# A change to a kernel

A Trainium2 kernel in raw Bass. Each change is traced through the code before it is run; then its result is given, and at the end why.

## The inputs

The reference program's inputs, by name, type and shape:

~~~text
x: float32 [6250, 128]
src: int32 [200000]
dst: int32 [200000]
edge_type_32: int32 [200000]
edge_weight: float32 [200000]
edge_weight1: float32 [200000, 1]
L0_gnn_W1: float32 [128, 256]
L0_gnn_b1: float32 [128]
L0_gnn_W2: float32 [128, 256]
L0_gnn_b2: float32 [128]
L1_gnn_weight: float32 [8, 128, 128]
L1_gnn_w_comp: float32 [32, 8]
L1_gnn_bias_param: float32 [128]
~~~

## The kernel

This version passes the check below. Parts that the changes do not touch are left out, as marked.

~~~python
import numpy as np
import concourse.bass as bass
from concourse import mybir
from contextlib import ExitStack
P = 128
N, E, D = 6250, 200000, 128
RELS, BASES = 32, 8
NBLK = -(-N // P)
NPAD = NBLK * P
NFULL = N // P
NREST = N - NFULL * P
HI = NPAD // P
TBLK = 13
TILES = 1568
# ... lines 15 to 23 left out
BATCH = 16
RING1 = 32
BY_ACT = 8
BY_POOL = 5
ON_DVE = BATCH - BY_POOL
ROW_GROUPS = [range(0, 5), range(5, 11), range(11, 18), range(18, 25)]
BY_SIGN = ROW_GROUPS[2][0]
SPAN = 8
STEP_TILES = 10
UNIT_TILES = 5
PARTS_OF_STEP = [(0, UNIT_TILES), (UNIT_TILES, STEP_TILES)]
HELD_UNITS = 7
HELD = HELD_UNITS * UNIT_TILES
BASIS = BASES * SPAN
REGION = 398
CLASSES = 7
CLASS_BLOCKS = NBLK // CLASSES
CLASS_TILES = 60
PER = 4
ROUNDS_SORTED = CLASS_TILES // PER
# ... lines 44 to 46 left out
WIDE = 42
WIDE_BASIS = BASES * WIDE
STEPS = (TILES - REGION) // STEP_TILES
RING_BLOCKS = 4
RING_NODES = RING_BLOCKS * P
RING_G = RING_NODES + SPAN
RING_S = RING_NODES + WIDE
# ... lines 54 to 59 left out
CHUNKS = []
for first, sizes, bank0 in PASSES:
    at = first
# ... lines 63 to 71 left out
OUT_CHUNKS = [(at, min(OUT_BLOCKS, NBLK - at)) for at in range(0, NBLK, OUT_BLOCKS)]
BLOCK_TILES = E // N
LATEST = 20
EARLIEST = LATEST + 2 * STEP_TILES - 2
NODES_SORTED = REGION * P * N // E
# ... lines 77 to 83 stand in the diff
    return max(AHEAD_S * r - EARLY_S, 0) // P
def group_of(i):
    return i % CLASSES * ROUNDS_SORTED + i // CLASSES
def ended_in(b):
    if b == NBLK - 1:
        return STEPS - 1
    return -(-(BLOCK_TILES * (b + 1) + LATEST - REGION) // STEP_TILES) - 1
EVENTS = [(ended_in(b), "gathered", b) for b in range(FIRST_G, NBLK)]
# ... lines 92 to 98 left out
def consumed(n):
    step, ring, b = EVENTS[n]
    return "kept" if in_both(b) and ring == "gathered" else "joined" if in_both(b) else "rectified"
def reused(n):
    step, ring, b = EVENTS[n]
    return b + RING_BLOCKS <= (NBLK - 1 if ring == "gathered" else LAST_S)
def wraps(n):
    step, ring, b = EVENTS[n]
# ... lines 107 to 109 left out
def events_to(step, what):
    return len([n for n, event in enumerate(EVENTS) if event[0] <= step and what(n)])
CHUNK_DONE = [max(EVENTS[n][0] for n in range(len(EVENTS)) if EVENTS[n][2] // OUT_BLOCKS == c) + 1 for c in range(len(OUT_CHUNKS))]
OUT_ORDER = sorted(range(len(OUT_CHUNKS)), key=lambda c: (CHUNK_DONE[c], c))
OUT_AT = []
for c in OUT_ORDER:
    OUT_AT.append(max(CHUNK_DONE[c], OUT_AT[-1] + 3 if OUT_AT and CHUNK_DONE[c] < STEPS - 2 else CHUNK_DONE[c]))
BLOCK_ORDER = [n for n in range(len(EVENTS)) if consumed(n) != "kept"]
def rectified_through(c):
    return len([n for n in BLOCK_ORDER if n <= max(m for m in BLOCK_ORDER if EVENTS[m][2] // OUT_BLOCKS == c)])
UNITS = []
for step in range(STEPS):
    if step == 0:
        UNITS.append((0, "turn", 0))
    UNITS.append((step, "tile", 0))
    if step < GROUPS:
        UNITS += [(step, "wide", i) for i in range(PER)]
# ... lines 127 to 132 stand in the diff
    return 2 * k + min(k, TYPED)
def scatter_after(t):
    return FIRST_SCATTER + t * 8 // 11
def rows_until(half):
    return sum(PARTS_OF_STEP[n % 2][1] - PARTS_OF_STEP[n % 2][0] for n in range(half % HELD_UNITS, half + 1, HELD_UNITS))
# ... lines 138 to 141 left out
def wraps_to(step, ring):
    return events_to(step, lambda n: EVENTS[n][1] == ring and wraps(n))
# ... lines 144 to 156 left out
RING = 16
# ... lines 158 to 161 left out
def regular(nc, flag, x, src, dst, etype, w, w1, lin1, b1, lin2, b2, Wrel, wcomp, brel, out):
    with ExitStack() as ctx:
        def sb(name, shape, dt=F32):
            return ctx.enter_context(nc.sbuf_tensor(name, shape, dt))
        def sem(name):
            return nc.alloc_semaphore(name=name)
# ... lines 168 to 182 left out
        ident = sb("ident", [P, P])
# ... lines 184 to 246 left out
        G = cut(0, HELD * D).rearrange("p (t c) -> p t c", c=D)
        C = [cut(4480 + j * STEP_TILES * BASIS, STEP_TILES * BASIS).rearrange("p (t b j) -> p t b j", b=BASES, j=SPAN) for j in range(2)]
        SUMS_S = cut(6272, BASES * RING_S).rearrange("p (b n) -> p b n", n=RING_S)
        SUMS_G = XT[:, 0:BASES * RING_G].rearrange("p (b n) -> p b n", n=RING_G)
        C2 = [cut(10880 + j * PER * WIDE_BASIS, PER * WIDE_BASIS).rearrange("p (t b j) -> p t b j", b=BASES, j=WIDE) for j in range(2)]
        HALF_ST2 = CLASS_BLOCKS * PER * P // 2
        ST2 = [h1_flat[:, j * HALF_ST2:(j + 1) * HALF_ST2].bitcast(BF16).rearrange("p (k e) -> p k e", e=PER * P) for j in range(2)]
        GT = [unused[:, j * 512:(j + 1) * 512] for j in range(2)]
        G2 = [cut(17280 + j * PER * D, PER * D).rearrange("p (t c) -> p t c", c=D) for j in range(2)]
        HR2 = [h1_flat[:, 3584 + j * 512:4096 + j * 512] for j in range(2)]
        HY2 = [h1_flat[:, 4608 + j * 512:5120 + j * 512] for j in range(2)]
# ... lines 258 to 263 left out
        PLACE2 = XT[:, 4944:4944 + PER * WIDE].rearrange("p (t j) -> p t j", j=WIDE)
# ... lines 265 to 287 left out
        def bank(b, n=512, off=0):
            return PS[:, b * 512 + off:b * 512 + off + n]
# ... lines 290 to 350 left out
        s_y = sem("residual_added")
# ... lines 352 to 366 left out
        s_coefc = sem("coefficients_copied")
        s_place = sem("places_scaled")
        s_c = sem("matrix_made")
        s_gath = [sem(f"nodes_gathered{j}") for j in range(HELD_UNITS)]
        s_u = sem("basis_sums_made")
        s_turned = sem("sources_turned_copied")
        s_bp = sem("blocks_multiplied")
        s_addg = sem("gathered_sums_added")
        s_adds = sem("sorted_sums_added")
        s_freed = sem("ring_blocks_zeroed")
        s_kept = sem("gathered_parts_kept")
# ... lines 378 to 384 stand in the diff
        s_r4 = sem("region_records_made")
        s_memb = sem("members_marked")
        s_tot = sem("class_totals_made")
        s_totc = sem("class_totals_copied")
# ... lines 389 to 406 left out
        def tiles_of(t, first, parts, n):
            return bass.AP(t.tensor, first, [[P, parts], [1, n]])
        def blocks_of(t, first, n):
            return bass.AP(t.tensor, first, [[P, P], [P * P, 12], [1, n]])
# ... lines 411 to 421 left out
        def messages_of(c):
            if OUT_CHUNKS[c][0] > LAST_S:
                return HR2[c % 2]
            return HR_MIXED if sum(OUT_CHUNKS[c]) > LAST_S + 1 else HR_SORTED
        def ring_block(ring, b):
            at = b % RING_BLOCKS * P
            return (SUMS_G if ring == "gathered" else SUMS_S)[:, :, at:at + P]
# ... lines 429 to 435 stand in the diff
        def _(sp):
            NATDi, NATD2i = NATD.bitcast(I32), NATD2.bitcast(I32)
            def natural(to, t, loaded):
                sp.dma_start(to[:, 0:12, :], blocks_of(t, 0, P)).then_inc(loaded, 16)
# ... lines 440 to 493 left out
            def types_spread(s):
# ... lines 495 to 501 left out
                if s < GROUPS:
                    first = group_of(s) * PER * P
                    for c in range(PER):
                        sp.dma_start(ETB2[s % 2][c * RELS:(c + 1) * RELS, :], bass.AP(srel_d.tensor, first + c * P, [[0, RELS], [1, P]])).then_inc(s_etb2[s % 2], 16)
# ... lines 506 to 516 left out
            def stored(m):
                at, nb = OUT_CHUNKS[OUT_ORDER[m]]
                sp.wait_ge(s_ln, len(CHUNKS) + m + 1)
                if at + nb <= NFULL:
                    sp.dma_start(rows(out, at, nb), HY2[m % 2][:, 0:nb * P].rearrange("p (b c) -> p b c", c=D)).then_inc(s_out[m % 2], 16)
                else:
                    sp.dma_start(out[NFULL * P:N, :], HY2[m % 2][0:NREST, 0:D]).then_inc(s_out[m % 2], 16)
# ... lines 524 to 531 left out
            def residual_loaded(m):
                at, nb = OUT_CHUNKS[OUT_ORDER[m]]
# ... lines 534 to 539 left out
                sp.dma_start(in_blocks(HY2[m % 2], nb), rows(x1_d, at, nb)).then_inc(s_resid[m % 2], 16)
            kept = loaded = 0
            for s in range(2, STEPS):
                while OUT_AT[kept] + 6 <= s:
                    stored(kept)
                    kept += 1
                while loaded < len(OUT_ORDER) and OUT_AT[loaded] <= s and loaded < kept + 2:
# ... lines 547 to 559 left out
        def _(pool):
# ... lines 561 to 567 left out
            nc.gpsimd.memset(ident[:], 1.0).then_inc(s_ident, 1)
# ... lines 569 to 631 left out
            kept = 0
# ... lines 633 to 652 left out
            for t in range(REGION, TILES):
                step, j = divmod(t - REGION, STEP_TILES)
                n, i = 2 * step + j // UNIT_TILES, j % UNIT_TILES
                if i == 0 and n >= HELD_UNITS:
                    half = n - HELD_UNITS
                    pool.wait_ge(s_u, UNIT[half // 2, "tile", half % 2] + 1)
                pool.indirect_dma_start(G[:, n % HELD_UNITS * UNIT_TILES + i, :], None, x1_d,
                                        bass.IndirectOffsetOnAxis(ap=SRC[:, t:t + 1], axis=0)).then_inc(s_gath[n % HELD_UNITS], 16)
        @block.scalar
        def _(act):
            act.wait_ge(s_heads, TBLK)
            for b in range(4):
                n = min(512, TBLK * P - b * 512)
                nc.scalar.activation(HEADS[:, b * 512:b * 512 + n], bank(b, n), ACT.Copy).then_inc(s_headc, 1)
            act.wait_ge(s_natw, 48)
            nc.scalar.activation(REC_of[:, 2, :], NATW.rearrange("p k c -> p (k c)"), ACT.Copy).then_inc(s_recw, 1)
# ... lines 669 to 677 left out
            for area in (NATS, NATE[:, 0:TYPED, :]):
                nc.scalar.activation(area, area.bitcast(I32), ACT.Copy).then_inc(s_natf, 1)
            act.wait_ge(s_wt, 1)
            nc.scalar.activation(WT_sb[:].rearrange("p a b -> p (a b)"), bank(7), ACT.Copy).then_inc(s_wtc, 1)
            def copied(k):
                n = windows_in(k)
                act.wait_ge(s_kt, k + 1)
                for j, t in enumerate((K1T, K2T, WWT)):
                    nc.scalar.activation(t[:, k * P:k * P + n], bank(6 + k % 2, n, j * P), ACT.Copy).then_inc(s_ktc, 1)
            def tiles(k):
                n = min(P, TILES - k * P)
                act.wait_ge(s_nt, k + 1)
                for j, t in ((0, SRC), (2, ET), (3, NORM)):
# ... lines 691 to 693 left out
                    nc.scalar.activation(t[:, k * P:k * P + m], bank(5, m, j * P), ACT.Copy).then_inc(s_ntc, 1)
            def weighted(n, q):
                if q == 0:
                    act.wait_ge(s_hot, n + 1)
                for i in (range(0, 4), range(4, BY_ACT))[q]:
                    v, r = n * BATCH + i, n % 2 * BATCH + i
                    nc.scalar.activation(S1[:, r, :], S1[:, r, :], ACT.Copy, scale=WWT[:, v:v + 1]).then_inc(s_wa, 1)
# ... lines 701 to 703 left out
            for k in range(WBLK):
                if k + 1 < WBLK:
                    copied(k + 1)
                for i in range(windows_in(k) // GROUP):
# ... lines 708 to 714 left out
                    nc.scalar.activation(ST[0:M1, n % 3, q * GROUP * P:(q + 1) * GROUP * P],
                                         PS[0:M1, q * GROUP * P:(q + 1) * GROUP * P], ACT.Copy).then_inc(s_ev, 1)
                    if i == 4 and k < TBLK:
                        tiles(k)
            def x_copied(c):
                n = min(4, NBLK - 4 * c) * P
                act.wait_ge(s_xt, c + 1)
                nc.scalar.activation(XT[:, c * 512:c * 512 + n], bank(7, n), ACT.Copy).then_inc(s_xtc, 1)
            for a, t in enumerate((SRC, LOC, ET, NORM)):
# ... lines 724 to 728 left out
                nc.scalar.activation(R4[:, :, a], t[:, 0:REGION], ACT.Copy).then_inc(s_r4, 1)
# ... lines 730 to 732 left out
            for h in PARTS:
                n = min(P, REGION - h * P)
                nc.scalar.activation(TOTALS[0:n, :, h], bank(7, CLASSES, 256 + h * CLASSES)[0:n, :], ACT.Copy).then_inc(s_totc, 1)
            for c, (at, nb, b) in enumerate(CHUNKS):
# ... lines 737 to 742 left out
                nc.scalar.activation(H1[:, at:at + nb, :].rearrange("p a b -> p (a b)"), bank(b, n), ACT.Copy).then_inc(s_h1, 1)
            def sorted_copied():
                act.wait_ge(s_tab2, 1)
                n = GROUPS * PER
                for t, at in ((LOC2, bank(7, n)), (NORM2, bank(0, n))):
                    nc.scalar.activation(t, at.rearrange("p (c q) -> p q c", c=PER), ACT.Copy).then_inc(s_sortcp, 1)
# ... lines 749 to 766 left out
            def applied(c):
# ... lines 768 to 770 left out
                for j in range(nb):
                    made = made_in(c)[:, j * P:(j + 1) * P]
                    last = nc.scalar.activation(made, made, ACT.Identity, scale=st[:, h, 4, j:j + 1], bias=st[:, h, 5, j:j + 1])
                last.then_inc(s_ln, 1)
            def halved(c):
                at, nb, b = CHUNKS[c]
                act.wait_ge(s_ln, c + 1)
                nc.scalar.activation(XS[:, at:at + nb, 0, :], in_blocks(made_in(c), nb), ACT.Copy).then_inc(s_high, 1)
                act.wait_ge(s_left, c + 1)
                nc.scalar.activation(XS[:, at:at + nb, 1, :], in_blocks(left_in(c), nb), ACT.Copy).then_inc(s_mid, 1)
# ... lines 781 to 801 left out
            def coefficients_copied(s):
# ... lines 803 to 807 left out
                nc.scalar.activation(COEF[s % 2][:, 0:n], bank(7, n), ACT.Copy).then_inc(s_coefc, 1)
            def sources_copied(i):
                act.wait_ge(s_gs, i + 1)
                if i >= 2:
                    act.wait_ge(s_u, UNIT[i - 2, "turn", 0] + 1)
                nc.scalar.activation(GT[i % 2], bank(2), ACT.Copy).then_inc(s_gc, 1)
            def turned_copied(i):
                n = UNIT[i, "turn", 0]
# ... lines 816 to 822 stand in the diff
                if consumed(n) == "kept":
                    nc.scalar.activation(kept_part(b), product_at(), ACT.Copy).then_inc(s_kept, 1)
                else:
# ... lines 826 to 832 stand in the diff
                        nc.scalar.activation(to, kept_part(b), ACT.Relu, bias=bcol[:, 1:2]).then_inc(s_act, 1)
                    else:
                        nc.scalar.activation(to, product_at(), ACT.Relu, bias=bcol[:, 1:2]).then_inc(s_act, 1)
                if reused(n):
                    width = P + (SPAN if ring == "gathered" else WIDE) * wraps(n)
                    at = b % RING_BLOCKS * P
                    sums = (SUMS_G if ring == "gathered" else SUMS_S)[:, :, at:at + width]
                    nc.scalar.activation(sums, zero[:, 0:1].unsqueeze(2).to_broadcast([P, BASES, width]), ACT.Copy).then_inc(s_freed, 1)
            def rooted(m):
                at, nb = OUT_CHUNKS[OUT_ORDER[m]]
# ... lines 843 to 851 left out
            for s in range(OUT_AT[-1] + 3):
# ... lines 853 to 856 left out
                for m in range(len(OUT_ORDER)):
                    if OUT_AT[m] == s - 1:
# ... lines 859 to 861 left out
                if s + 2 < STEPS:
# ... lines 863 to 866 left out
        def _(pe):
# ... lines 868 to 873 left out
            nc.tensor.matmul(bank(4, P), ident[:], iota[:], start=True, stop=True).then_inc(s_num, 1)
            pe.wait_ge(s_small, N_SMALL)
            for j in range(4):
                last = nc.tensor.transpose(bank(7, P, j * P), wtmp[:, j, :], ident[:])
# ... lines 878 to 880 left out
            def keys_transposed(k):
# ... lines 882 to 884 left out
                for j, a in enumerate((KEY[:, k % 2, :], GR[:, k % 3, 1, :], GR[:, k % 3, 2, :])):
                    last = nc.tensor.transpose(bank(6 + k % 2, P, j * P), a, ident[:])
                last.then_inc(s_kt, 1)
            def tiles_transposed(k):
# ... lines 889 to 891 left out
                for j, t in enumerate((NATS[:, k, :], NATD[:, k, 0:P], NATE[:, k, :], NATN[:, k, :])):
                    if j == 2 and k >= TYPED:
                        continue
                    last = nc.tensor.transpose(bank(5, P, j * P), t, ident[:])
# ... lines 896 to 922 left out
            def x_transposed(c):
# ... lines 924 to 929 left out
                for j in range(min(4, NBLK - 4 * c)):
                    last = nc.tensor.transpose(bank(7, P, j * P), X[:, 4 * c + j, :], ident[:])
# ... lines 932 to 942 left out
            def linear(l, c):
# ... lines 944 to 947 left out
                if l:
# ... lines 949 to 954 left out
                    elif to == 7 and c:
# ... lines 956 to 958 left out
            def turned(l, c):
# ... lines 960 to 964 left out
                for j in range(nb):
                    last = nc.tensor.transpose(bank(b, P, j * P), HR[c % 2][:, j * P:(j + 1) * P] if l else XT[:, cols(at + j, 1)], ident[:])
# ... lines 967 to 986 left out
            def sorted_transposed():
                pe.wait_ge(s_locn, 1)
                pe.wait_ge(s_sorted, 16)
                pe.wait_ge(s_y, PASS_CHUNKS[3][0])
                few = ident[0:GROUPS, 0:GROUPS]
# ... lines 992 to 996 left out
            for l in range(2):
                for p, (at, sizes, bank0) in enumerate(PASSES):
                    before = (l, p - 1) if p else (l - 1, 3)
                    for k in range(NBLK):
                        n = (l * 4 + p) * NBLK + k
                        pe.wait_ge(s_ld[n % 4], 16 * (n // 4 + 1))
                        if k == 0 and l * 4 + p >= 2:
# ... lines 1004 to 1006 left out
                            else:
                                pe.wait_ge(s_y, done - len(CHUNKS))
# ... lines 1009 to 1026 left out
                        if before[0] >= 0:
                            todo = list(PASS_CHUNKS[before[1]])
                            if before[0] == 0 and k % 4 == 1 and k // 4 < len(todo):
                                weight_sums(todo[k // 4])
                            if k % 4 == 0 and 1 <= k // 4 <= len(todo):
                                linear(before[0], todo[k // 4 - 1])
                            if k % 4 == 3 and 1 <= k // 4 <= len(todo):
                                turned(before[0], todo[k // 4 - 1])
            final = list(PASS_CHUNKS[3])
            linear(1, final[0])
            for c in final:
                if c + 1 in final:
                    linear(1, c + 1)
                turned(1, c)
            def coefficients(s):
# ... lines 1042 to 1047 stand in the diff
                for q in range(-(-STEP_TILES // 4)):
                    k = min(4, STEP_TILES - 4 * q)
                    last = nc.tensor.matmul(bank(7, k * BASES, q * 4 * BASES), RELT[s % 2][0:k * RELS, q * P:(q + 1) * P],
                                            wcd[0:k * RELS, 0:k, :].rearrange("p a b -> p (a b)"), start=True, stop=True)
                last.then_inc(s_coef, 1)
            def sources(i, part):
# ... lines 1054 to 1057 left out
                first = group_of(i) // ROUNDS_SORTED * CLASS_BLOCKS
                begin, end = SOURCE_PARTS[part]
                pe.wait_ge(s_low, CHUNK_OF[first + end - 1] + 1)
                for j in range(begin, end):
                    for a, rows_part in enumerate((XS[:, first + j, 0, :], XS[:, first + j, 1, :], LOW[:, first + j, :])):
                        last = nc.tensor.matmul(bank(2), rows_part, ST2[i % 2][:, j, :],
                                                start=(j == 0 and a == 0), stop=(j == CLASS_BLOCKS - 1 and a == 2))
# ... lines 1065 to 1078 stand in the diff
                half = 2 * s + i
                pe.wait_ge(s_c, half + 1)
# ... lines 1081 to 1087 stand in the diff
                n = UNIT[i, "turn", 0]
# ... lines 1089 to 1113 stand in the diff
            def result_transposed(m):
# ... lines 1115 to 1124 stand in the diff
            coefficients(1)
            for i in range(2):
                for part in range(len(SOURCE_PARTS)):
                    sources(i, part)
# ... lines 1129 to 1131 left out
            for s in range(OUT_AT[-1] + 1):
                if s < STEPS:
# ... lines 1134 to 1146 left out
                if s < STEPS:
# ... lines 1148 to 1150 left out
                if s + 2 < STEPS:
# ... lines 1152 to 1154 left out
                for m in range(len(OUT_ORDER)):
                    if OUT_AT[m] == s:
                        result_transposed(m)
        @block.vector
        def _(dve):
# ... lines 1160 to 1171 left out
            for k in range(TBLK):
                nc.vector.tensor_scalar(DIAG[:, k, :], ident[:], hc[:, k:k + 1], None, ALU.mult).then_inc(s_diag, 1)
# ... lines 1174 to 1184 left out
            link(nc.vector.tensor_copy(ident_h[:], ident[:]))
# ... lines 1186 to 1207 left out
            def violations():
# ... lines 1209 to 1214 left out
                link(nc.vector.tensor_scalar(JUNK[:, 0:2 * TBLK], JUNK[:, 0:2 * TBLK], float(SPAN), None, ALU.is_ge))
                link(nc.vector.scalar_tensor_tensor(JUNK[:, 0:TBLK], NATD[:, :, P - 1], float(N), JUNK[:, 0:TBLK], ALU.is_lt, ALU.mult))
                link(nc.vector.tensor_reduce(bad[:, 2:3], JUNK[:, 0:2 * TBLK], AX, ALU.add))
                for col, later, first, end, extra in ((3, LATEST, FIRST_G, NBLK - 1, 0), (4, EARLIEST, FIRST_G, NBLK - RING_BLOCKS, (RING_BLOCKS - 1) * P - SPAN)):
                    n, at = end - first, BLOCK_TILES * (first + 1) + later
                    heads = HEADS[:, at:at + BLOCK_TILES * (n - 1) + 1:BLOCK_TILES]
                    ends = JUNK[:, 256:256 + n]
                    link(nc.vector.tensor_scalar(ends, iota[:, 0:n], float(P), float(P * (first + 1) + extra), ALU.mult, ALU.add))
# ... lines 1223 to 1242 left out
            def batch(n):
                if n >= 2:
                    dve.wait_ge(s_bmm, (n - 1) * BATCH // GROUP)
                first = n % 2 * BATCH
                part, whole, rest = slice(first, first + ON_DVE), slice(first, first + BATCH), slice(first + BY_ACT, first + ON_DVE)
# ... lines 1248 to 1353 left out
            def stats(h, nb, count, to, by_act=False):
# ... lines 1355 to 1364 left out
                for j in range(nb):
                    made = to[:, j * P:(j + 1) * P]
                    link(nc.vector.tensor_scalar(made, made, mv[:, h, j, 0:1], st[:, h, 4, j:j + 1], ALU.subtract, ALU.mult))
                dve.sem_inc(s_ln, 1)
            def finished(c):
# ... lines 1370 to 1378 left out
                dve.sem_inc(s_y, 1)
# ... lines 1380 to 1425 left out
            def relations(s):
# ... lines 1427 to 1431 left out
                dve.wait_ge(s_etb[s % 2], 64 * (s // 2 + 1) + (16 if s == STEPS - 1 else 0))
# ... lines 1433 to 1435 left out
            def matrix(s):
                if s:
                    dve.wait_ge(s_c, 2 * s)
                link(nc.vector.tensor_tensor(PLACE, numbers(STEP_TILES, SPAN), spread(of_step(LOC, s), STEP_TILES, SPAN), ALU.is_equal))
                nc.vector.tensor_tensor(PLACE, PLACE, spread(of_step(NORM, s), STEP_TILES, SPAN), ALU.mult).then_inc(s_place, 1)
                dve.wait_ge(s_place, s + 1)
                dve.wait_ge(s_coefc, s + 1)
                coef = COEF[s % 2][:, 0:STEP_TILES * BASES].rearrange("p (t b) -> p t b", b=BASES)
                if s >= 2:
                    dve.wait_ge(s_u, UNIT[s - 2, "tile", 1] + 1)
                for first, end in PARTS_OF_STEP:
                    ks, n = slice(first, end), end - first
                    nc.vector.tensor_tensor(C[s % 2][:, ks, :, :], coef[:, ks, :].unsqueeze(3).to_broadcast([P, n, BASES, SPAN]),
                                            PLACE[:, ks, :].unsqueeze(2).to_broadcast([P, n, BASES, SPAN]), ALU.mult).then_inc(s_c, 1)
            def wide_matrix(i):
# ... lines 1451 to 1453 left out
                link(nc.vector.tensor_tensor(PLACE2, numbers(PER, WIDE), spread(LOC2[:, q, :], PER, WIDE), ALU.is_equal))
                link(nc.vector.tensor_tensor(PLACE2, PLACE2, spread(NORM2[:, q, :], PER, WIDE), ALU.mult))
                if i >= 2:
                    dve.wait_ge(s_u, UNIT[i - 2, "wide", PER - 1] + 1)
                dve.wait_ge(s_coefc, i + 1)
                coef = COEF[i % 2][:, STEP_TILES * BASES:(STEP_TILES + PER) * BASES].rearrange("p (t b) -> p t b", b=BASES)
                nc.vector.tensor_tensor(C2[i % 2], coef.unsqueeze(3).to_broadcast([P, PER, BASES, WIDE]),
                                        PLACE2.unsqueeze(2).to_broadcast([P, PER, BASES, WIDE]), ALU.mult).then_inc(s_c2, 1)
# ... lines 1462 to 1472 left out
            def tile_heads(s, i):
                first, end = PARTS_OF_STEP[i]
                return heads_loaded(table[0:1, REGION + s * STEP_TILES + first:REGION + s * STEP_TILES + end])
            def tile_added(s, i, j, base):
                n = UNIT[s, "tile", i]
                if j == 0:
                    dve.wait_ge(s_u, n + 1)
                count = added_tiles(s, i) - PARTS_OF_STEP[i][1] + PARTS_OF_STEP[i][0] + j
# ... lines 1481 to 1487 stand in the diff
                count = added_wide(i, c) - 1
# ... lines 1489 to 1495 stand in the diff
                step, ring, b = EVENTS[n]
                before = [m for m in events_in(step) if m < n and EVENTS[m][1] == ring and wraps(m)]
                if ring == "gathered":
                    dve.wait_ge(s_addg, added_after(step - 1, ring) + STEP_TILES + len(before))
                    nc.vector.tensor_tensor(SUMS_G[:, :, 0:SPAN], SUMS_G[:, :, 0:SPAN], SUMS_G[:, :, RING_NODES:RING_G], ALU.add).then_inc(s_addg, 1)
                else:
                    dve.wait_ge(s_adds, added_after(step - 1, ring) + PER + len(before))
                    nc.vector.tensor_tensor(SUMS_S[:, :, 0:WIDE], SUMS_S[:, :, 0:WIDE], SUMS_S[:, :, RING_NODES:RING_S], ALU.add).then_inc(s_adds, 1)
            def joined(n):
                step, ring, b = EVENTS[n]
                dve.wait_ge(s_bp, n + 1)
                dve.wait_ge(s_kept, b - FIRST_G + 1)
                nc.vector.tensor_tensor(kept_part(b), kept_part(b), product_at(), ALU.add).then_inc(s_join, 1)
# ... lines 1509 to 1517 stand in the diff
                for j in range(nb):
                    link(nc.vector.bn_aggr(mv[:, h, j, :], bn[:, h, j, :]))
                dve.sem_inc(s_var, 1)
            def normalized(m):
                at, nb = OUT_CHUNKS[OUT_ORDER[m]]
# ... lines 1523 to 1525 left out
                for j in range(nb):
                    made = HY2[h][:, j * P:(j + 1) * P]
                    link(nc.vector.tensor_scalar(made, made, mv[:, h, j, 0:1], st[:, h, 4, j:j + 1], ALU.subtract, ALU.mult))
# ... lines 1529 to 1532 left out
            relations(1)
            sources(0)
            matrix(0)
            wide_matrix(0)
            sources(1)
# ... lines 1538 to 1544 stand in the diff
                if s < STEPS:
                    for j, base in enumerate(first):
# ... lines 1547 to 1554 stand in the diff
                if s < GROUPS:
                    wide_added(s, 0, wide[0])
                    wide_added(s, 1, wide[1])
                if s + 1 < GROUPS:
                    wide_matrix(s + 1)
                for n in events_in(s - 1):
                    if consumed(n) == "joined":
                        joined(n)
                for m in range(len(OUT_ORDER)):
                    if OUT_AT[m] == s - 2:
                        normalized(m)
                if s < STEPS:
                    freed = events_to(s - 1, reused)
                    if freed:
                        dve.wait_ge(s_freed, freed)
                    if s < GROUPS:
                        wide_added(s, 2, wide[2])
                        wide_added(s, 3, wide[3])
                    for j, base in enumerate(rest):
                        tile_added(s, 1, j, base)
                for n in events_in(s):
                    if wraps(n):
                        wrapped(n)
# ... lines 1578 to 1584 stand in the diff
    return -(-n // m) * m
def due(count):
    return not (isinstance(count, int) and count == 0)
def rounds(eng, n, step):
# ... lines 1589 to 1601 left out
class Sort:
    def __init__(self, shift, lanes):
        self.shift, self.window = shift, 1 << shift
        self.bins = NPAD >> shift
        self.wide = self.bins + 1
        self.lanes = lanes
        self.cells = lanes * self.wide
# ... lines 1609 to 1619 left out
def general(nc, flag, x, src, dst, etype, w, w1, lin1, b1, lin2, b2, Wrel, wcomp, brel, out):
    with ExitStack() as ctx:
        def sb(name, shape, dt=F32):
            return ctx.enter_context(nc.sbuf_tensor("general_" + name, shape, dt))
        def sem(name):
            return ctx.enter_context(nc.semaphore("general_" + name))
# ... lines 1626 to 1639 left out
        G = sb("G", [P, RING, D + 1])
        sel = sb("sel", [P, RING, P])
        ident = sb("ident", [P, P])
# ... lines 1643 to 1651 left out
        gflat = G[:].rearrange("p t c -> p (t c)")
# ... lines 1653 to 1702 left out
        def bank(b, n=512, off=0):
            return PS[:, b * 512 + off:b * 512 + off + n]
# ... lines 1705 to 1771 left out
        def _(sp):
            with irregular(sp):
# ... lines 1774 to 1796 left out
                sp.dma_start(S[0][:, 0:RING, :], by_tile[:, 0:RING, :]).then_inc(srt[0]["first"], 16)
# ... lines 1798 to 1875 left out
        def _(act):
            with irregular(act):
# ... lines 1878 to 1887 left out
                def fill(s):
                    d = srt[s]
                    def step(i):
                        for h in range(2):
                            if due(i * (HALF * 16)):
                                act.wait_ge(d["scat"][h], i * (HALF * 16))
                            for wd, a in enumerate(words[s]):
                                to = (rringf if wd else rring)[:, h * HALF:(h + 1) * HALF, wd]
                                nc.scalar.activation(to, a[:, bass.ds(i * RING + h * HALF, HALF)], ACT.Copy).then_inc(d["rec"], 1)
# ... lines 1897 to 1906 left out
                nc.scalar.activation(WT_sb[:].rearrange("p a b -> p (a b)"), bank(7), ACT.Copy).then_inc(s_wtc, 1)
                for l in range(2):
                    d = lay[l]
                    if l == 0:
                        act.wait_ge(srt[0]["first"], 16)
# ... lines 1912 to 1915 left out
                    def step(i, own):
                        for q in range(4):
# ... lines 1918 to 1921 left out
                            nc.scalar.activation(idx[:, ks], S[0][:, frm, 0], ACT.Copy).then_inc(d["idx"][q], 1)
                            if due(i * QUART + T0[l]):
                                act.wait_ge(d["sel"][q], i * QUART + T0[l])
                            nc.scalar.activation(rringf[:, ks, 1:3], Sf[0][:, frm, 1:3], ACT.Copy).then_inc(d["rec"][q], 1)
                        if own:
                            if due(i):
                                act.wait_ge(d["ownT"], i)
                            nc.scalar.activation(own_st.rearrange("p (b c) -> p b c", c=D), (X, H1)[l][:, bass.ds(i * SEPT, SEPT), :], ACT.Copy).then_inc(d["ownst"], 1)
# ... lines 1930 to 1935 left out
                    def transposed(i):
# ... lines 1937 to 1939 left out
                        nc.scalar.activation(meanT, trs(), ACT.Copy).then_inc(d["trc"], 1)
# ... lines 1941 to 1965 left out
                def records(i):
                    nc.scalar.activation(rringf[:, :, 1:4], Sf[1][:, bass.ds(i * RING, RING), 1:4], ACT.Copy).then_inc(d["rec"][0], 1)
                def indices(i, q):
                    nc.scalar.activation(idx[:, q * QUART:(q + 1) * QUART], S[1][:, bass.ds(i * RING + q * QUART, QUART), 0], ACT.Copy).then_inc(d["idx"][q], 1)
                def relations(i):
                    act.wait_ge(d["relT"], i + 1)
                    nc.scalar.activation(relT.rearrange("p a b -> p (a b)"), bank(0), ACT.Copy).then_inc(d["relTc"], 1)
                def step(i, ahead):
# ... lines 1974 to 1976 left out
                    for q in range(4):
# ... lines 1978 to 1984 left out
                        for k in range(0, QUART, 2):
                            t = q * QUART + k
                            act.wait_ge(d["mm"][q], i * QUART + (T0[2] + k + 2))
                            nc.scalar.activation(Ub[:, :, t:t + 2, :].rearrange("p b t j -> p t b j"),
                                                 basis_sums(t, 2).rearrange("p (t b j) -> p t b j", t=2, j=DWIN), ACT.Copy).then_inc(d["uc"][q], 1)
# ... lines 1990 to 2007 left out
        def _(pe):
            with irregular(pe):
# ... lines 2010 to 2075 left out
                for l in range(2):
                    d = lay[l]
                    def step(i, own):
                        for q in range(4):
# ... lines 2080 to 2085 left out
                            for t in range(q * QUART, (q + 1) * QUART):
                                nc.tensor.matmul(sums(t), sel[:, t, :], G[:, t, :], start=True, stop=True).then_inc(d["mm"][q], 1)
# ... lines 2088 to 2142 left out
                def step(i, before, ahead):
                    for q in range(4):
# ... lines 2145 to 2149 left out
                        elif before is not None:
                            pe.wait_ge(d["uc"][q + 2], before * 2 + 2)
# ... lines 2152 to 2173 left out
        def _(dve):
            with irregular(dve):
# ... lines 2176 to 2216 left out
                def starts(s):
                    st, d, L = SORTS[s], srt[s], SORTS[s].lanes
                    tiles, incl, ones_r, first = (tot[:, j, 0:st.bins] for j in range(4))
# ... lines 2220 to 2358 left out
                nc.vector.memset(G[:, :, D:D + 1], 1.0).then_inc(s_rows, 1)
# ... lines 2360 to 2396 left out
                                nc.vector.tensor_tensor(a, a, sums(t), ALU.add).then_inc(d["add"][q], 1)
# ... lines 2398 to 2478 left out
                        nc.vector.tensor_tensor(a, a, bank(6 + t // HALF, DWIN, t % HALF * DWIN), ALU.add).then_inc(d["add"][q], 1)
# ... lines 2480 to 2490 left out
                def joined(i):
# ... lines 2492 to 2529 left out
~~~

## The check

Each version is built for the chip and then run in the instruction-level simulator with its race detector on. The run must end, and the outputs must be finite and agree with the reference within bounds. A version can fail by a data race, a semaphore race, a deadlock, NaN or inf, wrong values, a read of memory that it has not written, or a refusal by the build. The simulator fills memory that was never written with NaN and refuses most reads of bytes that still belong to an earlier tile.

## Change 1, to the kernel above

~~~diff
--- before.py
+++ after.py
@@ -77,7 +77,8 @@
 FIRST_G = (NODES_SORTED - 64) // P
 LAST_S = (NODES_SORTED + 64) // P
 AHEAD_S, EARLY_S = 112, 116
-UNIT_BANKS = [0, 1, 5, 6]
+UNIT_BANKS = [0, 1, 3, 4, 5, 6]
+RING_BANKS = len(UNIT_BANKS)
 KEPT_CHUNK = 10
 SOURCE_PARTS = [(0, 3), (3, 5), (5, CLASS_BLOCKS)]
 def sorted_begun(r):
@@ -127,6 +128,8 @@
     UNITS.append((step, "tile", 1))
     if step + 1 < GROUPS:
         UNITS.append((step + 1, "turn", 0))
+    UNITS += [(step, "result", m) for m in range(len(OUT_AT)) if OUT_AT[m] == step]
+UNITS += [(step, "result", m) for step in range(STEPS, OUT_AT[-1] + 1) for m in range(len(OUT_AT)) if OUT_AT[m] == step]
 UNIT = {u: n for n, u in enumerate(UNITS)}
 TYPED = -(-REGION // P)
 def copies_to(k):
@@ -378,7 +381,6 @@
         s_join = sem("parts_joined")
         s_act = sem("messages_rectified")
         s_resid = [sem(f"residual_loaded{j}") for j in range(2)]
-        s_ft = sem("messages_transposed")
         s_out = [sem(f"out_stored{j}") for j in range(2)]
         s_sortc = sem("sort_constants_made")
         s_pad = sem("slots_padded")
@@ -429,7 +431,7 @@
         def kept_part(b):
             return KEPT[:, (b - FIRST_G) * P:(b - FIRST_G + 1) * P]
         def product_at():
-            return bank(4, P)
+            return bank(7, P, 256)
         def in_blocks(t, nb):
             return t[:, 0:nb * P].rearrange("p (k c) -> p k c", c=D)
         @block.sync
@@ -816,7 +818,7 @@
                 act.wait_ge(s_u, n + 1)
                 if i >= 2:
                     act.wait_ge(s_u, UNIT[i - 2, "wide", PER - 1] + 1)
-                nc.scalar.activation(G2[i % 2].rearrange("p t c -> p (t c)"), bank(UNIT_BANKS[n % 4]), ACT.Copy).then_inc(s_turned, 1)
+                nc.scalar.activation(G2[i % 2].rearrange("p t c -> p (t c)"), bank(UNIT_BANKS[n % RING_BANKS]), ACT.Copy).then_inc(s_turned, 1)
             def block_taken(n):
                 step, ring, b = EVENTS[n]
                 act.wait_ge(s_bp, n + 1)
@@ -826,7 +828,8 @@
                     c = b // OUT_BLOCKS
                     earlier = [o for o in range(len(OUT_CHUNKS)) if o < c and messages_of(o) is messages_of(c)]
                     if earlier:
-                        act.wait_ge(s_ft, OUT_ORDER.index(earlier[-1]) + 1)
+                        m = OUT_ORDER.index(earlier[-1])
+                        act.wait_ge(s_u, UNIT[OUT_AT[m], "result", m] + 1)
                     to = messages_of(c)[:, b % OUT_BLOCKS * P:(b % OUT_BLOCKS + 1) * P]
                     if consumed(n) == "joined":
                         act.wait_ge(s_join, b - FIRST_G + 1)
@@ -1042,6 +1045,9 @@
                 pe.wait_ge(s_rel, marked_to(s))
                 if s:
                     pe.wait_ge(s_coefc, s)
+                before = events_to(s - 3, lambda n: True)
+                if before:
+                    product_taken(before - 1)
                 if s < GROUPS:
                     nc.tensor.matmul(bank(7, PER * BASES, STEP_TILES * BASES), RELT2[s % 2],
                                      wcd[0:PER * RELS, 0:PER, :].rearrange("p a b -> p (a b)"), start=True, stop=True)
@@ -1065,14 +1071,16 @@
                 if end == CLASS_BLOCKS:
                     last.then_inc(s_gs, 1)
             def unit_bank_free(n):
-                if n >= 4:
-                    step, kind, i = UNITS[n - 4]
+                if n >= RING_BANKS:
+                    step, kind, i = UNITS[n - RING_BANKS]
                     if kind == "tile":
                         pe.wait_ge(s_addg, added_tiles(step, i))
                     elif kind == "wide":
                         pe.wait_ge(s_adds, added_wide(step, i))
+                    elif kind == "turn":
+                        pe.wait_ge(s_turned, step + 1)
                     else:
-                        pe.wait_ge(s_turned, step + 1)
+                        pe.wait_ge(s_y, len(CHUNKS) + i + 1)
             def tiles_summed(s, i):
                 n = UNIT[s, "tile", i]
                 unit_bank_free(n)
@@ -1081,7 +1089,7 @@
                 pe.wait_ge(s_gath[half % HELD_UNITS], 16 * rows_until(half))
                 first, end = PARTS_OF_STEP[i]
                 for j in range(end - first):
-                    last = nc.tensor.matmul(bank(UNIT_BANKS[n % 4], BASIS, j * BASIS), G[:, half % HELD_UNITS * UNIT_TILES + j, :],
+                    last = nc.tensor.matmul(bank(UNIT_BANKS[n % RING_BANKS], BASIS, j * BASIS), G[:, half % HELD_UNITS * UNIT_TILES + j, :],
                                             C[s % 2][:, first + j, :, :].rearrange("p b j -> p (b j)"), start=True, stop=True)
                 last.then_inc(s_u, 1)
             def sources_turned(i):
@@ -1089,25 +1097,28 @@
                 unit_bank_free(n)
                 pe.wait_ge(s_gc, i + 1)
                 for c in range(PER):
-                    last = nc.tensor.transpose(bank(UNIT_BANKS[n % 4], P, c * P), GT[i % 2][:, c * P:(c + 1) * P], ident[:])
+                    last = nc.tensor.transpose(bank(UNIT_BANKS[n % RING_BANKS], P, c * P), GT[i % 2][:, c * P:(c + 1) * P], ident[:])
                 last.then_inc(s_u, 1)
             def wide_summed(i, c):
                 n = UNIT[i, "wide", c]
                 unit_bank_free(n)
                 pe.wait_ge(s_turned, i + 1)
                 pe.wait_ge(s_c2, i + 1)
-                nc.tensor.matmul(bank(UNIT_BANKS[n % 4], WIDE_BASIS), G2[i % 2][:, c, :], C2[i % 2][:, c, :, :].rearrange("p b j -> p (b j)"),
+                nc.tensor.matmul(bank(UNIT_BANKS[n % RING_BANKS], WIDE_BASIS), G2[i % 2][:, c, :], C2[i % 2][:, c, :, :].rearrange("p b j -> p (b j)"),
                                  start=True, stop=True).then_inc(s_u, 1)
+            def product_taken(n):
+                if consumed(n) == "kept":
+                    pe.wait_ge(s_kept, len([m for m in range(n + 1) if consumed(m) == "kept"]))
+                elif consumed(n) == "joined":
+                    pe.wait_ge(s_join, len([m for m in range(n + 1) if consumed(m) == "joined"]))
+                else:
+                    pe.wait_ge(s_act, len([m for m in range(n + 1) if consumed(m) != "kept"]))
             def block_multiplied(n):
                 step, ring, b = EVENTS[n]
                 pe.wait_ge(s_addg if ring == "gathered" else s_adds, added_after(step, ring))
+                pe.wait_ge(s_coefc, min(step + 3, STEPS))
                 if n:
-                    if consumed(n - 1) == "kept":
-                        pe.wait_ge(s_kept, len([m for m in range(n) if consumed(m) == "kept"]))
-                    elif consumed(n - 1) == "joined":
-                        pe.wait_ge(s_join, len([m for m in range(n) if consumed(m) == "joined"]))
-                    else:
-                        pe.wait_ge(s_act, len([m for m in range(n) if consumed(m) != "kept"]))
+                    product_taken(n - 1)
                 for a in range(BASES):
                     last = nc.tensor.matmul(product_at(), Wr[:, a, :], ring_block(ring, b)[:, a, :], start=(a == 0), stop=(a == BASES - 1))
                 last.then_inc(s_bp, 1)
@@ -1115,10 +1126,11 @@
                 c = OUT_ORDER[m]
                 at, nb = OUT_CHUNKS[c]
                 pe.wait_ge(s_act, rectified_through(c))
-                pe.wait_ge(s_y, len(CHUNKS) + m)
+                n = UNIT[OUT_AT[m], "result", m]
+                unit_bank_free(n)
                 for j in range(nb):
-                    last = nc.tensor.transpose(bank(3, P, j * P), messages_of(c)[:, j * P:(j + 1) * P], ident[:])
-                last.then_inc(s_ft, 1)
+                    last = nc.tensor.transpose(bank(UNIT_BANKS[n % RING_BANKS], P, j * P), messages_of(c)[:, j * P:(j + 1) * P], ident[:])
+                last.then_inc(s_u, 1)
             pe.wait_ge(s_relu, len(CHUNKS))
             pe.wait_ge(s_y, len(CHUNKS))
             coefficients(0)
@@ -1481,7 +1493,7 @@
                 if count:
                     dve.wait_ge(s_addg, count)
                 a = SUMS_G[:, :, bass.ds(base, SPAN)]
-                nc.vector.tensor_tensor(a, a, bank(UNIT_BANKS[n % 4], BASIS, j * BASIS).rearrange("p (b j) -> p b j", j=SPAN), ALU.add).then_inc(s_addg, 1)
+                nc.vector.tensor_tensor(a, a, bank(UNIT_BANKS[n % RING_BANKS], BASIS, j * BASIS).rearrange("p (b j) -> p b j", j=SPAN), ALU.add).then_inc(s_addg, 1)
             def wide_added(i, c, base):
                 n = UNIT[i, "wide", c]
                 dve.wait_ge(s_u, n + 1)
@@ -1489,7 +1501,7 @@
                 if count:
                     dve.wait_ge(s_adds, count)
                 a = SUMS_S[:, :, bass.ds(base, WIDE)]
-                nc.vector.tensor_tensor(a, a, bank(UNIT_BANKS[n % 4], WIDE_BASIS).rearrange("p (b j) -> p b j", j=WIDE), ALU.add).then_inc(s_adds, 1)
+                nc.vector.tensor_tensor(a, a, bank(UNIT_BANKS[n % RING_BANKS], WIDE_BASIS).rearrange("p (b j) -> p b j", j=WIDE), ALU.add).then_inc(s_adds, 1)
             def wide_heads(s):
                 return heads_loaded(TABLE2[:, PER * group_of(s):PER * (group_of(s) + 1)]) if s < GROUPS else []
             def wrapped(n):
@@ -1509,9 +1521,10 @@
             def summed(m):
                 at, nb = OUT_CHUNKS[OUT_ORDER[m]]
                 n, h = nb * P, m % 2
-                dve.wait_ge(s_ft, m + 1)
+                dve.wait_ge(s_u, UNIT[OUT_AT[m], "result", m] + 1)
                 dve.wait_ge(s_resid[h], 16 * (m // 2 + 1))
-                nc.vector.tensor_tensor(HY2[h][:, 0:n], bank(3, n), HY2[h][:, 0:n], ALU.add).then_inc(s_y, 1)
+                made = bank(UNIT_BANKS[UNIT[OUT_AT[m], "result", m] % RING_BANKS], n)
+                nc.vector.tensor_tensor(HY2[h][:, 0:n], made, HY2[h][:, 0:n], ALU.add).then_inc(s_y, 1)
                 dve.wait_ge(s_y, len(CHUNKS) + m + 1)
                 for j in range(nb):
                     link(nc.vector.bn_stats(bn[:, h, j, :], HY2[h][:, j * P:(j + 1) * P]))
@@ -1538,7 +1551,7 @@
             relations(2)
             sources(2)
             dve.wait_ge(s_zero, 2)
-            first = tile_heads(0, 0)
+            first, wide, rest = tile_heads(0, 0), wide_heads(0), tile_heads(0, 1)
             for s in range(OUT_AT[-1] + 3):
                 if KEPT_CHUNK + s < len(CHUNKS):
                     split(KEPT_CHUNK + s)
@@ -1547,8 +1560,6 @@
                         tile_added(s, 0, j, base)
                 if s + 1 < STEPS:
                     matrix(s + 1)
-                if s < STEPS:
-                    wide, rest = wide_heads(s), tile_heads(s, 1)
                 for m in range(len(OUT_ORDER)):
                     if OUT_AT[m] == s - 1:
                         summed(m)
@@ -1578,7 +1589,7 @@
                 if s + 3 < GROUPS:
                     sources(s + 3)
                 if s + 1 < STEPS:
-                    first = tile_heads(s + 1, 0)
+                    first, wide, rest = tile_heads(s + 1, 0), wide_heads(s + 1), tile_heads(s + 1, 1)
                 if s + 3 < STEPS:
                     relations(s + 3)
 def up(n, m):
~~~

### Trace

1. The diff, in order.
- `UNIT_BANKS` grows from 0,1,5,6 to 0,1,3,4,5,6, and `RING_BANKS` is 6.
- `UNITS` gains "result" entries after each step's turn entry, plus entries for steps at or past `STEPS`.
- `s_ft` is removed.
- `product_at()` moves from bank 4 to bank 7, columns 256..383.
- `turned_copied`, `tiles_summed`, `sources_turned`, `wide_summed`, `tile_added` and `wide_added` index modulo 6.
- `block_taken` waits on `s_u` for a result unit.
- `coefficients(s)` waits `product_taken` for the last event up to step s-3. `block_multiplied` waits `s_coefc >= min(step + 3, STEPS)`.
- `unit_bank_free` looks back 6 and waits on `s_y` for results.
- `result_transposed` and `summed` use a ring bank, with `s_u`.
- The vector queue loads `first, wide, rest` together, one step early.

2. The schedule in numbers. STEPS = (1568-398)/10 = 117. GROUPS is taken as 7*15 = 105 and OUT_BLOCKS as 4; both definitions are left out. NODES_SORTED = 1592, so FIRST_G = 1528//128 = 11 and LAST_S = 1656//128 = 12. `ended_in`: b=11 gives 0, b=12 gives 3, b=19 gives 26, b=47 gives ceil(1158/10)-1 = 115, b=48 gives 116. Gathered-only chunks 4 to 12 are done at 27, 39, 52, 65, 78, 91, 103, 116, 117. Sorted chunks fall near 42, 77 and 105. `OUT_AT` rises throughout, ending 116, 117.

3. Does the `UNITS` order equal the tensor queue's order, on which every `s_u` count rests? Step 0 is turn0 = 0, tile0 = 1, wide = 2..5, tile1 = 6, turn1 = 7. The result entry follows the turn of step+1. In the queue `result_transposed(m)` is the last thing in iteration s, after the `if s < STEPS` and `if s + 2 < STEPS` groups. The lines issuing the turn are left out, but no printed place for them follows the results. Result 12 has step 117; the loop runs `range(OUT_AT[-1] + 1)`, up to 117, and `UNITS` covers it. Both go through m in ascending order. The counts match.

4. Is a ring bank rewritten before its reader is done? Unit n waits for the reader of n-6. A tile waits for `s_addg`, a wide unit for `s_adds`, a turn for `s_turned`, a result for `s_y >= len(CHUNKS) + i + 1`. The last is incremented by the `tensor_tensor` that reads `made`, so it marks completion of that read. Example with a result R in step s: R+1 is tile0(s+1), R+2..R+5 are wide, and R+6 is tile1(s+1), which waits for `summed`. Readers wait `s_u` at unit+1. No two engines meet on a ring bank.

5. Can that wait cycle? tile1(s+1) needs `summed(m)`, which the vector queue runs in iteration s+1 (`OUT_AT[m] == s - 1` in its own numbering), after `tile_added(s+1, 0)` and before `wide_added`. It needs tile0(s+1), R and the residual, all ahead of tile1. R itself waits R-6 = wide 0 of step s, added in vector iteration s, which needs only units already issued. Past step 105 the distances are longer in steps: R12 at 117 looks back through R11, both tiles of 116 and both of 115 to tile1(114). No cycle.

6. First use of banks 3 and 4. Units 2 and 3 take them in step 0, earlier than before. Earlier users include the layer passes and the `s_num` matmul. The tensor queue waits `s_relu >= len(CHUNKS)` and `s_y >= len(CHUNKS)` before `coefficients(0)`. The second counts finished chunks of the last layer, whose sums consume the turned products. The exact readers are left out. The printed waits cover both kinds of chunk product, and `made_in`/`left_in` are operands whose definitions are not visible. Nothing printed reads banks 3 or 4 afterwards.

7. Bank 7 shared by coefficients and products. Coefficients take 80 + 32 = 112 columns, the product 256..383, so bytes are disjoint. The Trainium skill's PSUM page makes bank and quadrant the collision unit, read against read included, so disjoint columns do not excuse anything. Do a product read and a coefficient write or copy meet? An event of step e is multiplied after `s_coefc >= e+3`, so sets 0..e+2 have been copied out. Set e+3 starts only after `product_taken` of the last event through step e. Earlier events are taken because `block_multiplied(n)` waits for n-1. The ACT copy of set e+3 follows its matmul, so it too is after a DVE `joined` read. Both directions close. At the end, step 115 gives min(118,117) = 117 and step 116 gives 117, both reachable.

8. Could product and coefficient waits deadlock? The vector side runs `joined` for `events_in(s - 1)` in iteration s, so multiplication of step s-1 events in tensor iteration s is consistent. It needs `s_coefc >= s+2`: sets through s+1, whose last matmul belongs to iteration s-1. Then `coefficients(s+2)` in iteration s wants events through s-1 taken. That closes if the multiplications precede it. The call of `block_multiplied` lies in left-out lines; the groups before line 1151 are its natural place, but this is not printed. `joined` stands after wide 0 and 1, whose units come earlier. ACT takes products of s-1 before the copy guarded by `s + 2 < STEPS`, as far as the printed shape shows.

9. Accumulation bits. The same page says `first_mm` clears the bits of the whole bank in the written quadrants. A coefficient matmul between the 8 product matmuls would break the sum. The loop `for a in range(BASES)` is issued unbroken, and matmuls complete in program order on this engine. Coefficient pieces each have start and stop and do not accumulate. The data already there is not cleared. Closed.

10. `product_taken` counts. Kept counts only kept events, joined counts `s_join`, rectified counts all non-kept through n; ACT adds `s_act` once per non-kept event in order. Event 0 (block 11, gathered) is kept: `coefficients(3)` waits `s_kept >= 1`. `events_to(-3)` is 0 for set 0. The function is defined before the first call of `coefficients`. Closed.

11. `s_ft` replaced. ACT's reuse of a message buffer waits for the result unit of the earlier chunk: the same transposes, now with `s_u`. The dropped wait of result m on `s_y` for m-1 guarded bank 3 only, and the ring waits replace it. `HY2[h]` is still guarded by `s_resid`. The result needs at most 4*128 = 512 columns, one bank.

12. Heads loaded early. Are 14 values live at once safe, where 9 were (wide and rest)? `heads_loaded` is left out. A helper with one fixed register set would already have clobbered `wide` by `rest`. Distinct fixed sets per size would fail now, since `first` and `rest` both hold 5; that cannot be excluded or shown. Indices stay in range: `wide_heads(s + 1)` returns an empty list from 105, and tile heads stop at s+1 = 116, ending at table index 1568. `wide_heads(0)` moves ahead of only `split`, `tile_added` and `matrix(1)`; `table` and `TABLE2` are not written by any of these as printed. `wide_matrix(0)` already stands before it.

13. Weighing. No certain fault was found. The riskiest access is the DVE or ACT read of bank 7 beside coefficient traffic; it is closed by `pe.wait_ge(s_coefc, min(step + 3, STEPS))` together with `product_taken(before - 1)`. What remains is the unseen register handling in `heads_loaded` and the unseen position of the block calls. The forecast is a pass.

Verdict before the run: it passes the check (chance of passing: 78 in 100).

### Result

The version passed the check. It also gave the right result on a Trainium2 chip.

## Why change 1 passed

A near version deadlocked:

~~~text
DeadlockException: Deadlock detected!
simulate(): machine quiescent with 5 timeline(s) still parked — deadlock:
  Core 0: PE waits for ACT, ACT waits for PE.
  The program has branches, so an instruction said to be still to come may never run.
  Core 0: PE is stuck at I-24522 (EventSemaphore, just before kernel.py:1107): sources_turned_copied (Sem201) is 41 and must be >= 42. ACT I-13443 (Activation, kernel.py:822) would add 1, but comes 1 instruction after I-13442, where ACT is stuck; 63 more instructions would add to it.
[cut]
~~~

From that version to this one:

~~~diff
--- before.py
+++ after.py
@@ -382,5 +382,4 @@
         s_act = sem("messages_rectified")
         s_resid = [sem(f"residual_loaded{j}") for j in range(2)]
-        s_ft = sem("messages_transposed")
         s_out = [sem(f"out_stored{j}") for j in range(2)]
         s_sortc = sem("sort_constants_made")
@@ -830,5 +829,6 @@
                     earlier = [o for o in range(len(OUT_CHUNKS)) if o < c and messages_of(o) is messages_of(c)]
                     if earlier:
-                        act.wait_ge(s_ft, OUT_ORDER.index(earlier[-1]) + 1)
+                        m = OUT_ORDER.index(earlier[-1])
+                        act.wait_ge(s_u, UNIT[OUT_AT[m], "result", m] + 1)
                     to = messages_of(c)[:, b % OUT_BLOCKS * P:(b % OUT_BLOCKS + 1) * P]
                     if consumed(n) == "joined":
@@ -1131,5 +1131,5 @@
                 for j in range(nb):
                     last = nc.tensor.transpose(bank(UNIT_BANKS[n % RING_BANKS], P, j * P), messages_of(c)[:, j * P:(j + 1) * P], ident[:])
-                last.then_inc(s_ft, 1)
+                last.then_inc(s_u, 1)
             pe.wait_ge(s_relu, len(CHUNKS))
             pe.wait_ge(s_y, len(CHUNKS))
@@ -1522,5 +1522,5 @@
                 at, nb = OUT_CHUNKS[OUT_ORDER[m]]
                 n, h = nb * P, m % 2
-                dve.wait_ge(s_ft, m + 1)
+                dve.wait_ge(s_u, UNIT[OUT_AT[m], "result", m] + 1)
                 dve.wait_ge(s_resid[h], 16 * (m // 2 + 1))
                 made = bank(UNIT_BANKS[UNIT[OUT_AT[m], "result", m] % RING_BANKS], n)
~~~

`UNITS` gives every result a number, and waits on `s_u` ask for `UNIT[...] + 1`. Result transposes must therefore raise `s_u` in list order. `last.then_inc(s_u, 1)` in `result_transposed` does so. This rule comes from the code.

The near version raised `s_ft` there, so every later target on `s_u` was too high by the number of results before it. The printed formulas (block grouping of 4 inferred, since `OUT_BLOCKS` is not printed) put the first results at steps 27 and 39.

Turn 41 is issued in step 40, so two increments are missing. `turned_copied(41)` waits for `UNIT[41, "turn", 0] + 1`. With one missing, tile unit 0 of step 41 would fill the gap. With two, a further unit is needed, and that is wide unit 0 of group 41. `wide_summed(41, 0)` first waits for `s_turned >= 42`.

The message fits. `sources_turned_copied` is the name of `s_turned`; it is 41 and must be 42. ACT is one instruction short of the Activation that would raise it. The shown part does not name the semaphore ACT waits on, but both waits printed before that Activation in `turned_copied` are on `s_u`. In this version each unit adds one, and turn 41's own transposes suffice.

The trace in hindsight. Step 3 decided it: it matched the `UNITS` order with the tensor queue, "on which every `s_u` count rests", though it did not dwell on the `s_u` increment itself, which steps 1 and 11 name only in passing ("with `s_u`", "now with `s_u`"). Steps 4 and 5 close bank reuse and cycles; their distances recount correctly, as do the steps 27, 39, 52 to 117 of step 2.

Steps 2, 6, 8 and 12 rest partly on left-out lines: `OUT_BLOCKS` and `GROUPS`, the readers of banks 3 and 4, the place of the `block_multiplied` calls, and `heads_loaded`. The passing run settles the last two for the simulator, and the chip run gave the right result. It does not show which unseen line protects them.

To carry over. When new units join a numbered list whose positions serve as semaphore targets, check that each new unit raises that same semaphore exactly once, at its place in the issuing queue. Then follow the first waits after one and after two new units.
